# A change to a kernel

A Trainium2 kernel in raw Bass. Each change is traced through the code before it is run; then its result is given, and at the end why.

## The inputs

From the reference program:

~~~python
kernel_name = 'mk_xattn_ffn_d2_seqx_r8_412e62'
~~~

The reference program's inputs, by name, type and shape:

~~~text
x: float32 [8, 128, 256]
ctx_2048: float32 [8, 128, 256]
L0_xattn_encoding: float32 [2, 1, 1, 256, 8]
L0_xattn_Wq: float32 [128, 128]
L0_xattn_bq: float32 [128]
L0_xattn_Wk: float32 [128, 128]
L0_xattn_bk: float32 [128]
L0_xattn_Wv: float32 [128, 128]
L0_xattn_bv: float32 [128]
L0_xattn_Wm: float32 [128, 128]
L0_xattn_bm: float32 [128]
L0_ffn_router_weight: float32 [16, 256]
L0_ffn_e_bias: float32 [16]
L0_ffn_w_up: float32 [16, 256, 128]
L0_ffn_w_down: float32 [16, 128, 256]
L0_ffn_shared_up: float32 [256, 512]
L0_ffn_shared_down: float32 [512, 256]
L1_xattn_Wq: float32 [256, 256]
L1_xattn_Wk: float32 [256, 256]
L1_xattn_Wv: float32 [256, 256]
L1_ffn_W: float32 [256, 256]
L1_ffn_bias: float32 [256]
L1_ffn_rw1: float32 [64, 256]
L1_ffn_rb1: float32 [64]
L1_ffn_rw2: float32 [32, 64]
L1_ffn_rb2: float32 [32]
L1_ffn_A: float32 [16, 16, 256]
L1_ffn_B: float32 [16, 256, 16]
L1_ffn_gates: float32 [16]
~~~

## The kernel

This version passes the check below. Parts that the changes do not touch are left out, as marked.

~~~python
from contextlib import ExitStack
import numpy as np
import concourse.bass as bass
from concourse import mybir
F32 = mybir.dt.float32
BF16 = mybir.dt.bfloat16
I32 = mybir.dt.int32
ALU = mybir.AluOpType
ACT = mybir.ActivationFunctionType
AX_X = mybir.AxisListType.X
P = 128
NB = 8
# ... lines 13 to 24 left out
NE = 16
INTER = 128
SHARED = 512
NCH = NE + SHARED // INTER
# ... lines 29 to 34 left out
TILES = 2 * TOK // P + NE - 1
TILE_PAIRS = (TILES + 1) // 2
# ... lines 37 to 41 left out
        self.eng, self.sem, self.base, self.n = eng, sem, 0, 0
    def then(self, ins):
        self.n += 1
        ins.then_inc(self.sem, 1)
        self.eng.wait_ge(self.sem, self.base + self.n)
# ... lines 47 to 51 left out
def build(nc, t, out):
    with ExitStack() as ctx:
        def sb(name, shape, dt=F32):
            return ctx.enter_context(nc.sbuf_tensor(name, shape, dt))
        def sem(name):
            return ctx.enter_context(nc.semaphore(name))
        psum = ctx.enter_context(nc.psum_tensor("psum", [P, 8, 512], F32))
# ... lines 59 to 104 left out
        before = sb("before", [P, P], BF16)
# ... lines 106 to 115 left out
        weight = sb("weight", [P, 2, NB])
# ... lines 117 to 120 left out
        top = [sb(f"top{i}", [P, NB]) for i in range(2)]
# ... lines 122 to 185 left out
        y_free = sem("y_free")
# ... lines 187 to 198 left out
        owner_ready = sem("owner_ready")
# ... lines 200 to 211 left out
        k_out = [sem(f"k_out{i}") for i in range(NB)]
        k_fill = sem("k_fill")
        t_full = sem("t_full")
        t_done = sem("t_done")
        u_full = sem("u_full")
        w_done = sem("w_done")
        r_done = sem("r_done")
        s_done = sem("s_done")
        d_full = sem("d_full")
        y_out = sem("y_out")
        y_stored = [sem(f"y_stored{i}") for i in range(OUT_DEPTH)]
        gathered = [sem(f"gathered{i}") for i in range(NB)]
        xt_full = sem("xt_full")
        xt_free = sem("xt_free")
        wm_full = sem("wm_full")
        lg_full = sem("lg_full")
        lg_taken = sem("lg_taken")
        hot_ready = sem("hot_ready")
# ... lines 230 to 235 stand in the diff
        experts_added = sem("experts_added")
        dve_step = sem("dve_step")
        pool_step = sem("pool_step")
        def misc(u):
            return psum[:, 4 + (u % 3 if u < A_END else u % 2), :]
        def exp_buf(k):
            return psum[:, 2 * (k % 2):2 * (k % 2) + 2, :]
        def pv_bank(i):
            return psum[:, 6 + i, :]
        def ffn_x(b):
            return (qstk if b < NB // 2 else kstk)[2][:].rearrange("p k n -> p (k n)").bitcast(F32)[
                :, (b % 4) * D:(b % 4 + 1) * D]
        def f32_of(stack):
            return stack[:].rearrange("p k n -> p (k n)").bitcast(F32)
        def tile_x(n):
            k = n % IN_DEPTH
            return prob[k // 2][:, (k % 2) * 2 * D:(k % 2 + 1) * 2 * D]
        def tile_xT(n):
# ... lines 254 to 279 left out
        def owners_on(engine):
            return nc.values_load_multi_w_load_instructions(
                owner_i[0:1, 0:TILES], engines=[engine], min_val=0, max_val=NE - 1, bass_reorder=False,
                skip_runtime_bounds_check_because="counted from zero and clamped to the last expert on chip")[1]
# ... lines 284 to 322 left out
        N_SHARED = NCH - NE
# ... lines 324 to 344 left out
            return first_use(C_FIRST, c_uses, C_STEPS, c_flags, b)
        C_END = c_base(NB)
        D_USES = [("o",), ("dxT", 4), ("dxT", 5), ("dxT", 6), ("dxT", 7), ("dh", 1), ("dlg", 1)]
        def d_index(use):
            return C_END + D_USES.index(use)
        C_KINDS = ([use_[0] for use_ in C_PRO]
                   + [use_[0] for b_ in range(NB) for spot_ in range(2 * C_STEPS) for use_ in c_uses(spot_, *c_flags(b_))]
                   + [use_[0] for use_ in D_USES])
        def until(kinds, u):
            return len([x for x in C_KINDS[0:u - B_END + 1] if x in kinds])
        def wait_freed(eng, u):
            kind = C_KINDS[u - B_END]
            if kind == "v":
                eng.wait_ge(v_copied, until(("v",), u))
            elif kind == "xT":
                eng.wait_ge(x_copied, until(("xT",), u))
            else:
                eng.wait_ge(misc_free, B_END + until(("q", "qT", "o", "dxT", "dh", "dlg"), u))
        def xt_bank(b):
# ... lines 364 to 370 stand in the diff
            return 96 * (b // SETS + 1) + 16 * (b % SETS == 0)
        def ones_of(eng, par):
            halves = vt[par][:].rearrange("m a (g t j) r -> m (a g) t j r", g=2, t=2)
            eng.memset(halves[:, :, 0, :, 24:25], 1.0)
            eng.memset(halves[:, :, 1, :, 17:18], 1.0).then_inc(pv_free, 1)
        def add_factors(eng):
            eng.tensor_tensor(qk[:], rope_ab[:, 0], rope_ab[:, 1], ALU.add).then_inc(qk_ready, 1)
        def take_rest(eng, par):
            eng.tensor_tensor(qk_rest[:], qk[:], parts[par][:, :, 0, :], ALU.subtract).then_inc(rest_done, 1)
        def take_third(eng, par, tens=slice(0, 2)):
            eng.tensor_tensor(parts[par][:, tens, 2, :], qk_rest[:, tens, :], parts[par][:, tens, 1, :], ALU.subtract
                              ).then_inc(lo_done, 1)
        block = ctx.enter_context(nc.Block())
        @block.sync
        def _(sp):
            def by_channel(par, ten, first, n):
                return scr[par, ten].rearrange("(c t) n -> c t n", t=8)[:, first:first + n, :]
            x_rows = t["x"].rearrange("b p d -> p b d")
            sp.dma_start(xall[:, 0:FIRST, :], x_rows[:, 0:FIRST, :]).then_inc(x_in[0], 16)
# ... lines 390 to 397 left out
            def write_queries(src, par, done):
                for part, (first, n) in enumerate(((0, 3), (3, 2), (5, 1))):
                    sp.dma_start(by_channel(par, 0, first, n), src[:, part:part + 1, :].broadcast_to((P, n, D))
# ... lines 401 to 410 left out
            def first_to_dram():
                src = parts[0]
                sp.wait_ge(hi_done, 1)
                sp.dma_start(by_channel(0, 0, 0, 3), src[:, 0, 0:1, :].broadcast_to((P, 3, D))).then_inc(parts_out[0], 16)
                sp.dma_start(by_channel(0, 1, 0, 4)[:, 0:4:3, :], src[:, 1, 0:1, :].broadcast_to((P, 2, D))
# ... lines 416 to 418 left out
                sp.dma_start(by_channel(0, 0, 3, 2), src[:, 0, 1:2, :].broadcast_to((P, 2, D))).then_inc(parts_out[0], 16)
                sp.dma_start(by_channel(0, 1, 1, 4)[:, 0:4:3, :], src[:, 1, 1:2, :].broadcast_to((P, 2, D))
# ... lines 421 to 463 left out
            sp.dma_start(by_key[:, :, TERMS:8, :].rearrange("b c t n -> c b (t n)"),
                         by_channel(0, 1, TERMS, 2).rearrange("c t n -> c (t n)").unsqueeze(1).broadcast_to((P, NB, 2 * D))
# ... lines 466 to 473 left out
            def keys_c_to_dram(b):
                sp.wait_ge(k_lo, b // 2 + 1)
                for first, n in ((0, 3), (3, 2), (5, 1)):
                    sp.dma_start(by_key[b, :, first:first + n, :], k_parts(b // 2)[:, b % 2, 0:n, :]
                                 ).then_inc(k_out[b], 16)
# ... lines 479 to 493 left out
                sp.wait_ge(parts_c[b], 48)
                for half in range(2):
                    sp.dma_start(qstk[b % SETS][:, 4 * half:4 * half + 4, :], stack_rows(b % SETS, 0, half)
                                 ).then_inc(stack_c[b % SETS][half], 16)
            def load_pair(n):
                if n >= IN_DEPTH:
                    sp.wait_ge(t_full, n - IN_DEPTH + 1)
                sp.dma_start(used(tile_x(n), n).rearrange("p (t d) -> p t d", d=D), pair_rows(sorted_x, n)
                             ).then_inc(tile_in[n % IN_DEPTH], 16)
            def store_pair(n):
                sp.wait_ge(y_out, n + 1)
                sp.dma_start(pair_rows(sorted_y, n), used(tile_y(n), n).rearrange("p (t d) -> p t d", d=D)
                             ).then_inc(y_stored[n % OUT_DEPTH], 16)
            sp.wait_ge(st_full, NB * PAIRS)
            sp.wait_ge(k_scaled, CTX_PAIRS)
            sp.wait_ge(scattered, 16 * 2 * NB)
            for n in range(IN_DEPTH):
                load_pair(n)
            for n in range(TILE_PAIRS):
# ... lines 513 to 521 stand in the diff
                sp.wait_ge(k_out[b], 48)
            sp.wait_ge(k_fill, 16)
            sp.wait_ge(gathered[1], 32)
            for b in range(SETS):
                keys_c_from_dram(b)
            for b in range(NB):
                if b >= SETS:
                    keys_c_from_dram(b)
                queries_c_to_dram(b)
                queries_c_from_dram(b)
            for b in range(NB):
                sp.wait_ge(result, b + 1)
                sp.dma_start(out[b], xall[:, b, :]).then_inc(out_done, 16)
            sp.wait_ge(out_done, 16 * NB)
        @block.tensor
        def _(pe):
            def project(b, w, bank):
                src = xn[b % 2][:] if w == 0 else ctx_all[:, b, :]
                for r in range(2):
# ... lines 541 to 660 left out
                    if b == NB - 1 and spot in (12, 14):
                        turn_x(spot // 2 - 6)
            def transposes(blocks, bank):
                for n, blk in enumerate(blocks):
                    last = nc.tensor.transpose(bank[:, n * P:(n + 1) * P], blk, eye[:])
                last.then_inc(misc_full, 1)
            def up(c, g):
                n = c * N_SHARED + g
                if n >= 2:
                    pe.wait_ge(relu_done, n - 1)
                else:
                    pe.wait_ge(k_raw, n + 1)
                pe.wait_ge(xt_free, 4 * c + 4)
                for f in range(2):
                    last = nc.tensor.matmul(psum[:, n % 2, :], wup[:, f, NE + g, :],
                                            xnT[:, f, c * HALF:(c + 1) * HALF], start=(f == 0), stop=(f == 1))
                last.then_inc(h_full, 1)
            def down(c, g):
                n = c * N_SHARED + g
# ... lines 680 to 688 stand in the diff
                                            start=(g == 0 and j % 2 == 0), stop=(g == N_SHARED - 1),
                                            skip_group_check=True)
                if g == N_SHARED - 1:
                    last.then_inc(y_full, 1)
            def logits(b):
                pe.wait_ge(xt_free, b + 1)
                if b == 0:
                    pe.wait_ge(pv_free, NB + 2)
                for f in range(2):
                    last = nc.tensor.matmul(lg_bank[:, b * NE:(b + 1) * NE], xnT[:, f, b * P:(b + 1) * P], wr[:, f, :],
                                            start=(f == 0), stop=(f == 1))
                last.then_inc(lg_full, 1)
            def rank():
                pe.wait_ge(const_ready, 2)
                pe.wait_ge(hot_ready, 1)
                h16 = hot16[:].rearrange("p b e -> p (b e)")
                nc.tensor.matmul(rank_bank[:, 0:P], before[:], h16, start=True, stop=False, skip_group_check=True)
                for s in range(1, NB):
# ... lines 707 to 712 left out
            def turn_context(p):
                if p >= 2:
                    pe.wait_ge(cT_free, p - 1)
                else:
                    pe.wait_ge(xt_free, NB - 1 + p)
                for n in range(4):
                    last = nc.tensor.transpose(psum[:, 4 + p % 2, n * P:(n + 1) * P],
                                               ctx_all[:, 2 * p + n // 2, (n % 2) * P:(n % 2 + 1) * P], eye[:])
                last.then_inc(cT_full, 1)
            def project_keys(p):
                pe.wait_ge(cT_free, p + 1)
                for t_ in range(2):
                    for f in range(2):
                        last = nc.tensor.matmul(psum[:, p, t_ * D:(t_ + 1) * D],
                                                ctx_all[:, 2 * p + t_, f * P:(f + 1) * P], wc[:, f, D:2 * D],
                                                start=(f == 0), stop=(f == 1))
                last.then_inc(k_full, 1)
            def turn_keys(p):
# ... lines 731 to 736 stand in the diff
                last.then_inc(kT_full, 1)
            pe.wait_ge(ffn_in, FFN_IN)
            for b in range(2, NB - 1):
                turn_x(b)
            for b in range(3):
                logits(b)
            pe.wait_ge(o3_ready, NB)
            output(wm_bank).then_inc(wm_full, 1)
            for b in range(3, NB - 1):
                logits(b)
            turn_x(NB - 1)
            logits(NB - 1)
            pe.wait_ge(w2_in, 16 * 6)
            turn_context(0)
            turn_context(1)
            project_keys(0)
            turn_context(2)
            project_keys(1)
# ... lines 755 to 760 left out
            for n in range(2 * N_SHARED):
                down(n // N_SHARED, n % N_SHARED)
                if n + 2 < 2 * N_SHARED:
                    up((n + 2) // N_SHARED, (n + 2) % N_SHARED)
# ... lines 765 to 827 left out
            def turn(n):
                pe.wait_ge(tile_in[n % IN_DEPTH], 16 * times_of(n % IN_DEPTH, n + 1, IN_DEPTH))
                if n >= 2:
                    pe.wait_ge(t_done, n - 1)
                for t_ in range(len(tiles_of(n))):
                    for f in range(2):
                        last = nc.tensor.transpose(psum[:, 6 + n % 2, (2 * t_ + f) * P:(2 * t_ + f + 1) * P],
                                                   tile_x(n)[:, (2 * t_ + f) * P:(2 * t_ + f + 1) * P], eye[:])
                last.then_inc(t_full, 1)
            def tile_up(n):
                pe.wait_ge(t_done, n + 1)
                pe.wait_ge(w_done, n + 1)
                if n >= 2:
                    pe.wait_ge(r_done, n - 1)
                for t_ in range(len(tiles_of(n))):
                    for f in range(2):
                        last = nc.tensor.matmul(psum[:, n % 2, t_ * P:(t_ + 1) * P],
                                                tile_w(n, t_)[:, f * P:(f + 1) * P],
                                                tile_xT(n)[:, (2 * t_ + f) * P:(2 * t_ + f + 1) * P],
                                                start=(f == 0), stop=(f == 1))
                last.then_inc(u_full, 1)
            def tile_down(n, experts):
                pe.wait_ge(s_done, n + 1)
                if n >= 2:
                    pe.wait_ge(y_out, n - 1)
                for t_, tile in enumerate(tiles_of(n)):
                    w = wdn[:, bass.ds(experts[tile], 1), :].rearrange("p o d -> p (o d)")
# ... lines 855 to 874 stand in the diff
                if n >= 2:
                    wait_freed(pe, u - 2)
                c_use(kind, b, b % 2, misc(u), u)
            pe.wait_ge(r_done, TILE_PAIRS)
            pe.wait_ge(y_out, TILE_PAIRS)
            scores_c(0, 0, 0)
            def slot_c(b0, i, shape):
                b = b0 + 2 * i
                o, m, t2, pqk, late = flags = c_flags(shape)
                n = 0
                for spot in range(2 * C_STEPS):
                    step = spot // 2
                    if spot % 2:
                        pv_c(b, b0 % 2, step)
                    elif step < C_STEPS - 1:
                        scores_c(b, b % SETS, step + 1)
                    elif m:
                        scores_c(b + 1, (b + 1) % SETS, 0)
                    for kind, *what in c_uses(spot, *flags):
# ... lines 894 to 915 left out
            def wide(b):
                if b >= 4:
                    pe.wait_ge(result, b - 3)
                for f in range(2):
                    last = nc.tensor.matmul(psum[:, b % 4, :], xnT[:, f, b * P:(b + 1) * P], wd[:, f, :],
                                            start=(f == 0), stop=(f == 1))
                last.then_inc(wide_done, 1)
            def flip_wxa(b):
# ... lines 924 to 926 left out
                for f in range(2):
                    last = nc.tensor.transpose(psum[:, 6 + b % 2, f * P:(f + 1) * P], wxa[b % 4][:, f * P:(f + 1) * P],
                                               eye[:])
                last.then_inc(wt_full, 1)
            def delta(b):
                pe.wait_ge(wt_done, b + 1)
                for f in range(2):
                    last = nc.tensor.matmul(psum[:, b % 4, 0:D], wxaT[b % 2][:, f, :], wb[:, f, :],
# ... lines 935 to 968 left out
        def _(act):
# ... lines 970 to 994 left out
            def zero_rows(first, n):
                act.dma_start(sorted_x[first * P:(first + n) * P, :].rearrange("(t p) d -> p t d", p=P),
                              zero_row[:].unsqueeze(1).broadcast_to((P, n, D))).then_inc(zeros_out, 16)
# ... lines 998 to 1025 left out
            def activate(c, g):
                n = c * N_SHARED + g
                act.wait_ge(h_full, n + 1)
                nc.scalar.activation(rel[n % 2][:], psum[:, n % 2, :], ACT.Relu).then_inc(relu_done, 1)
# ... lines 1030 to 1037 left out
            act.wait_ge(lg_taken, 1)
            nc.scalar.activation(sc[:], sc[:], ACT.Exp, scale=-1.0).then_inc(sig_ready, 1)
            def square_keys(p):
                act.wait_ge(k_full, p + 1)
                nc.scalar.activation(k_squares(p), psum[:, p, :], ACT.Square).then_inc(k_squared, 1)
                nc.scalar.copy(k_flat(p), psum[:, p, :]).then_inc(k_raw, 1)
            def keys_hi(p):
                if p == 2:
                    act.wait_ge(scattered, 16 * 2 * NB)
                act.wait_ge(kT_full, p + 1)
                nc.scalar.copy(k_parts(p)[:, :, 0, :], psum[:, 4 + p % 2, :].rearrange("p (t n) -> p t n", t=2)
                               ).then_inc(k_hi, 1)
            def keys_mid(p):
                act.wait_ge(k_rest, p + 1)
                nc.scalar.copy(k_parts(p)[:, :, 1, :], qk_rest[:]).then_inc(k_mid, 1)
            def take_weights(n):
                if n >= 2:
                    act.wait_ge(u_full, n - 1)
                for t_, tile in enumerate(tiles_of(n)):
                    w = wup[:, :, bass.ds(experts[tile], 1), :].rearrange("p f o i -> p f (o i)")
                    last = nc.scalar.copy(tile_w(n, t_).rearrange("p (f i) -> p f i", f=2), w)
                last.then_inc(w_done, 1)
            for p in range(CTX_PAIRS):
                act.wait_ge(cT_full, p + 1)
                nc.scalar.copy(ctx_all[:, 2 * p:2 * p + 2, :].rearrange("p t n -> p (t n)"), psum[:, 4 + p % 2, :]
                               ).then_inc(cT_free, 1)
                if p >= 1:
                    square_keys(p - 1)
# ... lines 1066 to 1090 stand in the diff
            def first_parts_c(u, bank, par, gone):
                act.wait_ge(misc_full, u + 1)
                if gone is not None:
                    act.wait_ge(parts_c[gone], 48)
                nc.scalar.copy(parts[par][:, 0, 0, :], bank[:, 0:D]).then_inc(hi_done, 1)
            def second_parts_c(u, par):
                wait_freed(act, u)
                nc.scalar.copy(parts[par][:, 0, 1, :], qk_rest[:, 0, :]).then_inc(mid_done, 1)
            def take_values_c(b, u, bank):
                act.wait_ge(misc_full, u + 1)
                if b >= 2:
                    act.wait_ge(pv_done, NB * QUADS + (b - 1) * C_STEPS)
                nc.scalar.copy(vt[b % 2][:].rearrange("m a h r -> m (a h) r")[:, :, 8:16],
                               bank[:, 0:D].rearrange("m (h d) -> m h d", d=HD)).then_inc(v_copied, 1)
            def take_x_c(u, bank):
                act.wait_ge(misc_full, u + 1)
                nc.scalar.copy(xT1[:], bank[:, 0:D].rearrange("p (f n) -> p f n", f=2)).then_inc(x_copied, 1)
            for n, (kind, b) in enumerate(C_PRO):
                u = B_END + n
# ... lines 1110 to 1159 left out
            def take_wxa(b):
# ... lines 1161 to 1163 left out
                nc.scalar.copy(wxaT[b % 2][:], psum[:, 6 + b % 2, 0:D].rearrange("p (f n) -> p f n", f=2)
# ... lines 1165 to 1173 left out
        def _(pool):
# ... lines 1175 to 1199 left out
            def normalize(b):
                nc.gpsimd.tensor_scalar(xn[b % 2][:], xall[:, b, :], nmean[:, b:b + 1], rstd[:, b:b + 1],
                                        ALU.add, ALU.mult).then_inc(xn_ready, 1)
            def divide(b):
# ... lines 1204 to 1209 left out
                for g in range(2):
                    last = nc.gpsimd.tensor_tensor(
                        o[:, g], cells[:, g, :, 0:2 * HD].rearrange("p n (t d) -> p n t d", d=HD),
                        by[:, g].unsqueeze(3).broadcast_to((P, 8, 2, HD)), ALU.mult)
# ... lines 1214 to 1255 left out
            pool.wait_ge(slots_ready, 1)
# ... lines 1257 to 1264 left out
                pool.wait_ge(k_mid, p + 1)
                nc.gpsimd.tensor_tensor(k_parts(p)[:, :, 2, :], qk_rest[:], k_parts(p)[:, :, 1, :], ALU.subtract
                                        ).then_inc(k_lo, 1)
            def third_c(b):
                pool.wait_ge(mid_done, NB + b + 1)
                take_third(nc.gpsimd, b % 2, 0)
            for r in range(OUT_DEPTH):
                pool.wait_ge(y_stored[r], 16 * times_of(r, TILE_PAIRS, OUT_DEPTH))
            for b in range(6):
                gather(b)
            third_c(0)
            for b in (6, 7):
                gather(b)
            def add_experts(b):
                pool.wait_ge(gathered[b], 32)
                for k in range(2):
                    steps.then(nc.gpsimd.tensor_scalar(gather_buf(b, k), gather_buf(b, k), weight[:, k, b:b + 1], 1.0,
                                                       ALU.mult, ALU.mult))
                steps.then(nc.gpsimd.tensor_tensor(gather_buf(b, 0), gather_buf(b, 0), gather_buf(b, 1), ALU.add))
# ... lines 1284 to 1289 stand in the diff
            for b in range(NB - 2, NB):
                third_c(b)
        @block.vector
        def _(dve):
            steps = Steps(dve, dve_step)
            def rsqrt(o, var, scale, eps, n, work=None):
                v, a = work or (rs_v[:, 0:n], rs_a[:, 0:n])
                steps.then(nc.vector.tensor_scalar(v, var, scale * ROOT_GAIN ** 2,
                                                   eps if not isinstance(eps, float) else eps * ROOT_GAIN ** 2,
                                                   ALU.mult, ALU.add))
                steps.then(nc.vector.tensor_scalar(o.bitcast(I32), v.bitcast(I32), -0.5, float(RSQRT_GUESS),
                                                   ALU.mult, ALU.add))
                for gain in (1.0, STEP_GAIN):
                    steps.then(nc.vector.tensor_tensor(a, o, v, ALU.mult))
                    steps.then(nc.vector.tensor_tensor(a, a, o, ALU.mult))
                    steps.then(nc.vector.scalar_tensor_tensor(out=a, in0=a, scalar=-10 / 3 * gain, in1=a,
                                                              op0=ALU.add, op1=ALU.mult))
                    steps.then(nc.vector.scalar_tensor_tensor(out=o, in0=a, scalar=5.0 * gain ** 2, in1=o,
                                                              op0=ALU.add, op1=ALU.mult))
# ... lines 1309 to 1320 left out
            def normalize(b, par):
                nc.vector.tensor_scalar(xn[par][:], xall[:, b, :], mv[:, b, 0:1], rstd[:, b:b + 1] if isinstance(b, int)
                                        else rstd[:, bass.ds(b, 1)], ALU.subtract, ALU.mult).then_inc(xn_ready, 1)
# ... lines 1324 to 1331 left out
            def factors(ten, bank):
                for r in range(2):
                    last = nc.vector.scalar_tensor_tensor(
                        out=rope_ab[:, r, ten, :], in0=bank[:, r * D:(r + 1) * D],
                        scalar=cols[:, 2 * ten + r:2 * ten + r + 1], in1=rope[:, r, :], op0=ALU.add, op1=ALU.mult)
# ... lines 1337 to 1369 left out
            nc.vector.tensor_copy(fill[:, 1, 0], cols[:, 7:8].broadcast_to((P, D))).then_inc(fill_set, 1)
            dve.wait_ge(rope_in, 16)
            steps.then(nc.vector.tensor_scalar(rope[:, 1, :], rope[:, 1, :], cols[:, 6:7], None, ALU.mult))
            for use in PROLOGUE:
# ... lines 1374 to 1385 left out
                else:
# ... lines 1387 to 1400 left out
                    if (kind, b) == ("q", 1):
                        norm_stats(FIRST, NB - FIRST, 4)
                        normalize(2, 0)
                        nc.vector.tensor_scalar(nmean[:], mv[:, :, 0], -1.0, None, ALU.mult).then_inc(stats_ready, 1)
# ... lines 1405 to 1455 left out
            def spread(small, big, n):
                return small.unsqueeze(2).broadcast_to((P, big, n))
            def pick(hot_o, peak, v, groups, n):
                num = rows[:, 3 * NE:3 * NE + n] if n == NE else rows[:, 4 * NE - n:4 * NE]
                num = num.unsqueeze(1).broadcast_to((P, groups, n))
                th = hot_t[:].rearrange("p b e -> p (b e)")[:, 0:groups * n].rearrange("p (b e) -> p b e", e=n)
                low = top_i[:, 0:groups]
                steps.then(nc.vector.tensor_reduce(peak.unsqueeze(2), v, AX_X, ALU.max))
                steps.then(nc.vector.tensor_tensor(th, v, spread(peak, groups, n), ALU.is_equal))
                steps.then(nc.vector.tensor_tensor(th, th, num, ALU.mult))
                steps.then(nc.vector.tensor_reduce(low.unsqueeze(2), th, AX_X, ALU.min))
                steps.then(nc.vector.tensor_tensor(hot_o, num, spread(low, groups, n), ALU.is_equal))
            def drop(v, hot_i):
                steps.then(nc.vector.scalar_tensor_tensor(out=v, in0=hot_i, scalar=-3.0e38, in1=v,
                                                          op0=ALU.mult, op1=ALU.add))
# ... lines 1471 to 1479 left out
            nc.vector.tensor_tensor(sc[:], lg_bank.rearrange("p (b e) -> p b e", e=NE), spread(rstd[:], NB, NE), ALU.mult
                                    ).then_inc(lg_taken, 1)
            nc.vector.tensor_tensor(inv_var[:], rstd[:], rstd[:], ALU.mult)
# ... lines 1483 to 1485 left out
            steps.then(nc.vector.tensor_tensor(sel_s[:], sc[:], rows[:, 0:NE].unsqueeze(1).broadcast_to(
# ... lines 1487 to 1491 left out
            steps.then(nc.vector.tensor_reduce(gsum[:].rearrange("p b g -> p (b g)").unsqueeze(2),
                                               pair_sum[:], AX_X, ALU.max))
            other = gsum[:].unsqueeze(2).broadcast_to((P, NB, 4, 4))
            own = gsum[:].unsqueeze(3).broadcast_to((P, NB, 4, 4))
            before_me = earlier[:].unsqueeze(1).broadcast_to((P, NB, 4, 4))
# ... lines 1497 to 1499 left out
            steps.then(nc.vector.tensor_tensor(beats[:, 1], beats[:, 1], before_me, ALU.mult))
            steps.then(nc.vector.tensor_tensor(beats[:, 0], beats[:, 0], beats[:, 1], ALU.add))
            steps.then(nc.vector.tensor_reduce(gsum[:].rearrange("p b g -> p (b g)").unsqueeze(2),
                                               beats[:, 0].rearrange("p b g j -> p (b g) j"), AX_X, ALU.add))
            steps.then(nc.vector.tensor_scalar(gsum[:], gsum[:], 2.0, None, ALU.is_lt))
            steps.then(nc.vector.tensor_tensor(
                s4, s4, spread(gsum[:].rearrange("p b g -> p (b g)"), NB * 4, 4), ALU.mult))
            pick(hot[0][:], top[0][:], sel_s[:], NB, NE)
            drop(sel_s[:], hot[0][:])
            pick(hot[1][:], top[0][:], sel_s[:], NB, NE)
# ... lines 1510 to 1519 left out
            steps.then(nc.vector.scalar_tensor_tensor(
                out=hot_t[:], in0=page_end[:, 0:NE].unsqueeze(1).broadcast_to((P, NB, NE)), scalar=float(P),
                in1=ahead, op0=ALU.mult, op1=ALU.add))
            steps.then(nc.vector.tensor_tensor(picked[:], hot_all[:], hot_t[:].unsqueeze(1).broadcast_to(per),
                                               ALU.mult))
            steps.then(nc.vector.tensor_reduce(slot_f[:].unsqueeze(2),
                                               picked[:].rearrange("p k b e -> p (k b) e"), AX_X, ALU.add))
            nc.vector.tensor_copy(slots[:], slot_f[:]).then_inc(slots_ready, 1)
            ends = page_end[0:1, 1:NE + 1].unsqueeze(1).broadcast_to((1, TILES, NE))
            lot = lgT[0:1, 0:TILES * NE].rearrange("p (t e) -> p t e", e=NE)
            steps.then(nc.vector.tensor_tensor(lot, page_no[0:1], ends, ALU.is_ge))
            steps.then(nc.vector.tensor_reduce(owner[0:1, 0, :].unsqueeze(2), lot, AX_X, ALU.add))
            nc.vector.tensor_scalar(owner_i[0:1, :], owner[0:1, 0, :], float(NE - 1), None, ALU.min
                                    ).then_inc(owner_ready, 1)
            dve.wait_ge(slots_ready, 1)
            def expert_weights():
                per = [P, 2, NB, NE]
                steps.then(nc.vector.tensor_tensor(picked[:], hot_all[:], sc[:].unsqueeze(1).broadcast_to(per),
                                                   ALU.mult))
                steps.then(nc.vector.tensor_reduce(weight[:].rearrange("p k b -> p (k b)").unsqueeze(2),
                                                   picked[:].rearrange("p k b e -> p (k b) e"), AX_X, ALU.add))
                steps.then(nc.vector.tensor_tensor(top[0][:], weight[:, 0], weight[:, 1], ALU.add))
# ... lines 1542 to 1559 stand in the diff
            def take_tile_y(n):
                dve.wait_ge(d_full, n + 1)
                if n >= OUT_DEPTH:
                    dve.wait_ge(y_stored[n % OUT_DEPTH], 16 * times_of(n % OUT_DEPTH, n, OUT_DEPTH))
                nc.vector.tensor_copy(used(tile_y(n), n), used(psum[:, 2 + n % 2, :], n)).then_inc(y_out, 1)
            def add_experts(first, n):
                for b in range(first, first + n):
                    dve.wait_ge(gathered[b], 32)
                for k in range(2):
                    for b in range(first, first + n):
                        last = nc.vector.scalar_tensor_tensor(
                            out=xall[:, b, :], in0=gather_buf(b, k), scalar=weight[:, k, b:b + 1], in1=xall[:, b, :],
                            op0=ALU.mult, op1=ALU.add)
                    steps.then(last)
            def attend_norm(first, n):
                if first < 4:
                    add_experts(first, n)
                else:
                    dve.wait_ge(experts_added, first - 3)
# ... lines 1579 to 1582 left out
                if first > 3:
                    nc.vector.tensor_scalar(nmean[:, first:first + 1], mv[:, first:first + 1, 0], -1.0, None, ALU.mult
                                            ).then_inc(mean_ready, 1)
                steps.then(nc.vector.tensor_scalar(eps_v[:, first:first + n], mv[:, first:first + n, 1],
                                                   RMS_EPS * ROOT_GAIN ** 2, RMS_EPS * LN_EPS * ROOT_GAIN ** 2,
                                                   ALU.mult, ALU.add))
# ... lines 1589 to 1593 left out
            def reduce_keys(p):
                dve.wait_ge(k_squared, p + 1)
                return nc.vector.tensor_reduce(rope_ab[:, 0, 1, 64 * p:64 * p + 64].unsqueeze(2), heads(k_squares(p)),
                                               AX_X, ALU.add)
            def scale_keys(p):
                dve.wait_ge(k_raw, p + 1)
                nc.vector.tensor_tensor(heads(k_flat(p)), heads(k_flat(p)), rope_ab[:, 0, 0, 64 * p:64 * p + 64
                                        ].unsqueeze(2).broadcast_to((P, 64, HD)), ALU.mult).then_inc(k_scaled, 1)
            def rest_keys(p):
                dve.wait_ge(k_hi, p + 1)
                if p:
                    dve.wait_ge(k_lo, p)
                nc.vector.tensor_tensor(qk_rest[:], psum[:, 4 + p % 2, :].rearrange("p (t n) -> p t n", t=2),
                                        k_parts(p)[:, :, 0, :], ALU.subtract).then_inc(k_rest, 1)
            def c_use(kind, par, bank, b):
                if kind == "q":
                    dve.wait_ge(sq_done, b + 1)
                    steps.then(nc.vector.tensor_reduce(ss[:, 0:32].unsqueeze(2), heads(sq[:, 0:D]), AX_X, ALU.add))
                    rsqrt(rs[:, 0:32], ss[:, 0:32], 1.0 / HD, eps_v[:, b:b + 1], 32)
                    nc.vector.tensor_tensor(heads(qkn[:, 0]), heads(bank[:, 0:D]),
                                            rs[:, 0:32].unsqueeze(2).broadcast_to((P, 32, HD)), ALU.mult
# ... lines 1615 to 1624 left out
            def divide_c(b, i):
                dve.wait_ge(pv_done, NB * QUADS + b * C_STEPS + 2 * (i + 1))
                nc.vector.transpose(pvT[:], pv_bank(i)).then_inc(pv_free, 1)
                dve.wait_ge(pv_free, NB + 2 * b + i + 3)
                cells = pvT[:].rearrange("p (x r) -> p x r", r=32)
                steps.then(nc.vector.reciprocal(den[:, 0:16], cells[:, :, HD]))
                steps.then(nc.vector.tensor_tensor(
                    o2[:, i * P:(i + 1) * P].rearrange("p (n g d) -> p g n d", n=4, d=HD),
                    cells[:, :, 0:HD].rearrange("p (g n) d -> p g n d", g=4),
                    den[:, 0:16].rearrange("p (g n) -> p g n", g=4).unsqueeze(3).broadcast_to((P, 4, 4, HD)), ALU.mult))
                if i == 1:
                    nc.vector.transpose(o3[:], o2[:]).then_inc(o3_ready, 1)
            def c_pro(use):
                n = C_PRO.index(use)
                dve.wait_ge(misc_full, B_END + n + 1)
                c_use(use[0], use[1] % 2, misc(B_END + n), use[1])
            for p in range(CTX_PAIRS - 1):
                reduce_keys(p)
            steps.then(reduce_keys(CTX_PAIRS - 1))
# ... lines 1644 to 1661 stand in the diff
            center(1, 1)
            c_pro(("q", 0))
            c_pro(("qT", 0))
            attend_norm(2, 1)
            dve.wait_ge(x_copied, 1)
            center(2, 0)
            c_pro(("q", 1))
            c_pro(("qT", 1))
            attend_norm(3, 1)
            dve.wait_ge(x_copied, 2)
            center(3, 1)
            c_pro(("q", 2))
            c_pro(("qT", 2))
            attend_norm(4, 1)
            c_pro(("q", 3))
            def d_use(kind, n, bank):
                if kind == "dxT":
                    nc.vector.tensor_copy(xnT[:, :, n * P:(n + 1) * P],
                                          bank[:, 0:D].rearrange("p (f n) -> p f n", f=2)).then_inc(misc_free, 1)
                    if n % 4 < 2:
                        normalize(n + 2, n % 2)
                elif kind == "dh":
# ... lines 1684 to 1687 left out
                    nc.vector.tensor_tensor(eh[:], eh[:], zh[:], ALU.mult).then_inc(misc_free, 1)
                else:
                    lg = sel_s[:, 0:4, :]
                    h0, h1 = hot[0][:, 0:4, :], hot[1][:, 0:4, :]
                    for q in range(2):
                        row = rows[:, (q + 1) * NE:(q + 2) * NE].unsqueeze(1).broadcast_to((P, 4, NE))
                        src = bank[:, 0:4 * NE].rearrange("p (b e) -> p b e", e=NE) if q == 0 else lg
                        steps.then(nc.vector.tensor_tensor(lg, src, row, ALU.add))
                    pick(h0, top[0][:, 0:4], lg, 4, NE)
                    drop(lg, h0)
                    pick(h1, top[1][:, 0:4], lg, 4, NE)
                    nc.vector.tensor_tensor(top_i[:, 0:4], top[1][:, 0:4], top[0][:, 0:4], ALU.subtract
# ... lines 1700 to 1704 left out
            def weights_of(c):
                h0, h1 = hot[0][:, 0:4, :], hot[1][:, 0:4, :]
                dve.wait_ge(egap_done, c + 1)
                steps.then(nc.vector.tensor_scalar(top[0][:, 0:4], top_i[:, 0:4], 1.0, None, ALU.add))
                steps.then(nc.vector.reciprocal(top[0][:, 0:4], top[0][:, 0:4]))
                steps.then(nc.vector.tensor_tensor(top[1][:, 0:4], top_i[:, 0:4], top[0][:, 0:4], ALU.mult))
                steps.then(nc.vector.tensor_tensor(h0, h0, spread(top[0][:, 0:4], 4, NE), ALU.mult))
                steps.then(nc.vector.tensor_tensor(h1, h1, spread(top[1][:, 0:4], 4, NE), ALU.mult))
# ... lines 1713 to 1753 left out
            def weigh(b):
# ... lines 1755 to 1757 left out
                nc.vector.tensor_tensor(wxa[b % 4][:].rearrange("p (e r) -> p e r", e=NE),
                                        psum[:, b % 4, D:2 * D].rearrange("p (e r) -> p e r", e=NE),
                                        spread(comb[:, b, :], NE, D // NE), ALU.mult).then_inc(wxa_done, 1)
            def add_bias(b):
                steps.then(nc.vector.tensor_tensor(xall[:, b, :], xall[:, b, :], rows[:, 4 * NE:4 * NE + D], ALU.add))
            def finish(b):
                dve.wait_ge(delta_done, b + 1)
                nc.vector.tensor_tensor(xall[:, b, :], psum[:, b % 4, 0:D], xall[:, b, :], ALU.add
# ... lines 1766 to 1793 left out
def layouts(inp):
# ... lines 1795 to 1834 left out
    t = {"wr": blocks(a["L0_ffn_router_weight"].T), "rows": np.broadcast_to(row, (P, row.size)),
# ... lines 1836 to 1851 left out
~~~

## The check

Each version is built for the chip and then run in the instruction-level simulator with its race detector on. The run must end, and the outputs must be finite and agree with the reference within bounds. A version can fail by a data race, a semaphore race, a deadlock, NaN or inf, wrong values, a read of memory that it has not written, or a refusal by the build. The simulator fills memory that was never written with NaN and refuses most reads of bytes that still belong to an earlier tile.

## Change 1, to the kernel above

~~~diff
--- before.py
+++ after.py
@@ -230,6 +230,7 @@
         rank_full = sem("rank_full")
         k_raw = sem("k_raw")
         slots_ready = sem("slots_ready")
+        weights_ready = sem("weights_ready")
         v_copied = sem("v_copied")
         x_copied = sem("x_copied")
         mean_ready = sem("mean_ready")
@@ -364,7 +365,7 @@
             return psum[:, 4 + b % 2, :]
         wm_bank, lg_bank, rank_bank = psum[:, 6, 0:D], psum[:, 7, 0:NB * NE], psum[:, 6, 0:P + NE]
         def y_banks(y):
-            return psum[:, 2:4, :] if y % 2 == 0 else psum[:, 6:8, :]
+            return psum[:, 2:4, :] if y % 2 == 0 else psum[:, 4:6, :]
         def stack_rows(par, ten, half):
             return scr[par, ten].rearrange("(k r) n -> r k n", r=P)[:, 4 * half:4 * half + 4, :]
         def parts_count(b):
@@ -513,9 +514,9 @@
                 if n + IN_DEPTH < TILE_PAIRS:
                     load_pair(n + IN_DEPTH)
                 store_pair(n)
-                if n in (3, 7, 11, 14):
+                if n in (5, 9, 12, 15):
                     for b in range(2):
-                        keys_c_to_dram(2 * ((n + 1) // 4 - 1 + n // 14) + b)
+                        keys_c_to_dram(2 * ((n - 5) // 3) + b)
             for r in range(OUT_DEPTH):
                 sp.wait_ge(y_stored[r], 16 * times_of(r, TILE_PAIRS, OUT_DEPTH))
             for b in range(NB):
@@ -680,9 +681,6 @@
                 pe.wait_ge(a_done, n + 1)
                 if n == 0:
                     pe.wait_ge(k_raw, CTX_PAIRS)
-                if n == N_SHARED:
-                    pe.wait_ge(lg_taken, 1)
-                    pe.wait_ge(slots_ready, 1)
                 for j in range(4):
                     last = nc.tensor.matmul(y_banks(c)[:, j // 2, (j % 2) * D:(j % 2 + 1) * D],
                                             act2[n % 2][:, j * P:(j + 1) * P], wdn[:, NE + g, :],
@@ -731,6 +729,8 @@
                 pe.wait_ge(k_scaled, p + 1)
                 if p >= 2:
                     pe.wait_ge(k_rest, p - 1)
+                else:
+                    pe.wait_ge(y_free, 2)
                 for n in range(4):
                     last = nc.tensor.transpose(psum[:, 4 + p % 2, n * P:(n + 1) * P], k_flat(p)[:, n * P:(n + 1) * P],
                                                eye[:])
@@ -855,20 +855,22 @@
                     last = nc.tensor.matmul(psum[:, 2 + n % 2, t_ * D:(t_ + 1) * D],
                                             act2[n % 2][:, t_ * P:(t_ + 1) * P], w, start=True, stop=True)
                 last.then_inc(d_full, 1)
+            pe.wait_ge(lg_taken, 1)
+            pe.wait_ge(slots_ready, 1)
+            turn(0)
+            turn(1)
             pe.wait_ge(owner_ready, 1)
             experts = owners_on(mybir.EngineType.PE)
-            turn_keys(0)
-            turn_keys(1)
-            pe.wait_ge(y_free, 2)
-            for n in range(-2, TILE_PAIRS):
+            tile_up(0)
+            pe.wait_ge(y_free, 1)
+            for n in range(TILE_PAIRS):
                 if n + 2 < TILE_PAIRS:
                     turn(n + 2)
-                if 0 <= n + 1 < TILE_PAIRS:
+                if n + 1 < TILE_PAIRS:
                     tile_up(n + 1)
-                if n >= 0:
-                    tile_down(n, experts)
-                if n in (4, 7):
-                    turn_keys(2 + n // 7)
+                tile_down(n, experts)
+                if n in (1, 2, 5, 8):
+                    turn_keys((n + 1) // 3 + n // 2 % 2)
             pe.wait_ge(k_rest, CTX_PAIRS)
             for n, (kind, b) in enumerate(C_PRO):
                 u = B_END + n
@@ -1066,25 +1068,23 @@
             square_keys(CTX_PAIRS - 1)
             for n in range(2 * N_SHARED):
                 activate(n // N_SHARED, n % N_SHARED)
-            act.wait_ge(owner_ready, 1)
-            experts = owners_on(mybir.EngineType.Activation)
-            take_weights(0)
-            keys_hi(0)
+                if n == 2:
+                    act.wait_ge(owner_ready, 1)
+                    experts = owners_on(mybir.EngineType.Activation)
+                if n in (4, 5):
+                    take_weights(n - 4)
             for n in range(TILE_PAIRS):
-                if n + 1 < TILE_PAIRS:
+                if 2 <= n + 1 < TILE_PAIRS:
                     take_weights(n + 1)
                 wide = len(tiles_of(n)) * P
                 act.wait_ge(u_full, n + 1)
                 nc.scalar.activation(rel[n % 2][:, 0:wide], psum[:, n % 2, 0:wide], ACT.Relu).then_inc(r_done, 1)
                 act.wait_ge(r_done, n + 1)
                 nc.scalar.activation(act2[n % 2][:, 0:wide], rel[n % 2][:, 0:wide], ACT.Square).then_inc(s_done, 1)
-                if n == 0:
-                    keys_mid(0)
-                    keys_hi(1)
-                if n in (3, 7, 10):
-                    keys_mid((n + 1) // 4 + n // 10)
-                if n in (5, 8):
-                    keys_hi(2 + n // 8)
+                if n in (5, 8, 10, 13):
+                    keys_mid({5: 0, 8: 1, 10: 2, 13: 3}[n])
+                if n in (3, 4, 7, 11):
+                    keys_hi({3: 0, 4: 1, 7: 2, 11: 3}[n])
             def squares(b, u, bank):
                 act.wait_ge(misc_full, u + 1)
                 nc.scalar.activation(sq[:, 0:D], bank[:, 0:D], ACT.Square).then_inc(sq_done, 1)
@@ -1284,6 +1284,7 @@
                 nc.gpsimd.tensor_tensor(xall[:, b, :], gather_buf(b, 0), xall[:, b, :], ALU.add
                                         ).then_inc(experts_added, 1)
             third_c(1)
+            pool.wait_ge(weights_ready, 1)
             for b in range(4, NB):
                 add_experts(b)
                 third_c(b - 2)
@@ -1542,18 +1543,20 @@
                 steps.then(nc.vector.tensor_scalar(top[0][:], top[0][:], 1e-20, None, ALU.add))
                 steps.then(nc.vector.reciprocal(top[1][:], top[0][:]))
                 steps.then(nc.vector.tensor_tensor(top[1][:], top[1][:], inv_var[:], ALU.mult))
-                steps.then(nc.vector.tensor_tensor(weight[:], weight[:], top[1][:].unsqueeze(1).broadcast_to((P, 2, NB)),
-                                                   ALU.mult))
+                nc.vector.tensor_tensor(weight[:], weight[:], top[1][:].unsqueeze(1).broadcast_to((P, 2, NB)),
+                                        ALU.mult).then_inc(weights_ready, 1)
+                dve.wait_ge(weights_ready, 1)
             dve.wait_ge(w2_in, 16 * 6)
             steps.then(nc.vector.tensor_scalar(nrb1[:, 1:2], nrb1[:, 0:1], -1.0, None, ALU.mult))
-            def add_shared(c):
+            def add_shared(c, first=0, n=4):
                 dve.wait_ge(y_full, c + 1)
-                for j in range(4):
+                for j in range(first, first + n):
                     b = 4 * c + j
                     last = nc.vector.scalar_tensor_tensor(
                         out=xall[:, b, :], in0=y_banks(c)[:, j // 2, (j % 2) * D:(j % 2 + 1) * D],
                         scalar=inv_var[:, b:b + 1], in1=xall[:, b, :], op0=ALU.mult, op1=ALU.add)
-                last.then_inc(y_free, 1)
+                if first + n == 4:
+                    last.then_inc(y_free, 1)
             def take_turned(n):
                 dve.wait_ge(t_full, n + 1)
                 nc.vector.tensor_copy(used(tile_xT(n), n), used(psum[:, 6 + n % 2, :], n)).then_inc(t_done, 1)
@@ -1644,18 +1647,18 @@
             rsqrt(rope_ab[:, 0, 0, :], rope_ab[:, 0, 1, :], 1.0 / HD, RMS_EPS, D, (qk[:, 0, :], qk[:, 1, :]))
             for p in range(CTX_PAIRS):
                 scale_keys(p)
-            for c in range(2):
-                add_shared(c)
-            dve.wait_ge(y_free, 2)
-            expert_weights()
-            rest_keys(0)
+            add_shared(0)
             for n in range(TILE_PAIRS + 2):
                 if n < TILE_PAIRS:
                     take_turned(n)
+                if n in (1, 2):
+                    add_shared(1, 2 * n - 2, 2)
                 if n >= 2:
                     take_tile_y(n - 2)
-                if n in (4, 8, 11):
-                    rest_keys(n // 4 + n // 11)
+                if n in (5, 8, 10, 13):
+                    rest_keys({5: 0, 8: 1, 10: 2, 13: 3}[n])
+            dve.wait_ge(y_free, 2)
+            expert_weights()
             attend_norm(0, 1)
             center(0, 0)
             attend_norm(1, 1)
~~~

### Trace

1. The diff, hunk by hunk.
- A new semaphore `weights_ready`.
- `y_banks(1)` moves from PSUM banks 6-7 to 4-5.
- SP: the `keys_c_to_dram` trips become n = 5, 9, 12, 15, with a new index formula.
- PE `down`: the waits on `lg_taken` and `slots_ready` at n == N_SHARED go.
- PE `turn_keys`: p < 2 gains `y_free` ≥ 2 (banks 4-5).
- PE main part: those two waits come back before `turn(0)`, then `turn(1)`, `tile_up(0)`, `y_free` ≥ 1; the loop runs from 0, with `turn_keys` at n in (1, 2, 5, 8).
- ACT: the owners and `take_weights(0)`, `take_weights(1)` move into the activate loop; `keys_hi` and `keys_mid` get new trips.
- Pool: a wait on `weights_ready` before the `add_experts` loop over b = 4..7.
- DVE: `expert_weights` ends in `weights_ready`; `add_shared` takes a range; the order of `add_shared`, `rest_keys` and `expert_weights` changes.

2. Constants. With NB = 8 batches of P = 128 rows, TOK is taken as 1024 (its line is left out), so TILES = 16 + 15 = 31 and TILE_PAIRS = 16. The old trip `n in (3, 7, 11, 14)` and the old loop fit 16 pairs. N_SHARED = 512 // 128 = 4. CTX_PAIRS is 4: four pairs cover eight batches.

3. `y_banks(1)` in banks 4-5: does `down(1, 0)` write while something still reads there? The last earlier users are `turn_context(p)`, writing bank `4 + p % 2`, and the ACT copy that raises `cT_free`. The copy for p = 3 comes before `square_keys(3)` on ACT, and `down(0, 0)` waits `k_raw` ≥ CTX_PAIRS, raised by ACT after that copy. ACT is strict FIFO by the Trainium skill's PSUM page, and `project_keys(3)` itself waits `cT_free` ≥ 4. Closed.

4. Removed waits on banks 6-7. `lg_bank` is bank 7, `rank_bank` bank 6. `down(1, ·)` no longer touches them; the next writers are `turn(0)` (bank 6) and `turn(1)` (bank 7), which stand after `pe.wait_ge(lg_taken, 1)` and `pe.wait_ge(slots_ready, 1)`. `slots_ready` follows the DVE's use of the ranks in its own chain. The call of `rank()` is in left-out lines, but the old wait in `down(1, 0)` already required it before that point. No conflict appears.

5. `tile_down(0)` writes bank 2 and waits `y_free` ≥ 1, raised by the last instruction of `add_shared(0)`, which reads banks 2-3. `tile_up(0)` writes bank 0, last read by `activate` with n = 6; `down` for n = 6 and 7 waited `a_done` ≥ 7 and 8, whose producer lines are left out but which feeds from `rel`. Nothing printed breaks this.

6. SP index, `2 * ((n - 5) // 3) + b`: n = 5 gives 0, 9 gives 4 // 3 = 1, 12 gives 7 // 3 = 2, 15 gives 10 // 3 = 3. All eight batches are covered once.

7. PE index, `turn_keys((n + 1) // 3 + n // 2 % 2)`. `//` and `%` bind alike, left to right, so the second term is (n // 2) % 2.
- n = 1: 2 // 3 = 0, plus 0 % 2 = 0, gives 0.
- n = 2: 3 // 3 = 1, plus 1 % 2 = 1, gives 2.
- n = 5: 6 // 3 = 2, plus 2 % 2 = 0, gives 2.
- n = 8: 9 // 3 = 3, plus 4 % 2 = 0, gives 3.
The calls are 0, 2, 2, 3. Pair 1 is never turned and pair 2 is turned twice. What do the waits of the early `turn_keys(2)` do?

8. `turn_keys(2)` at PE trip n = 2 waits `k_scaled` ≥ 3, which DVE has raised before `add_shared(0)`, and then, since p >= 2, `pe.wait_ge(k_rest, p - 1)`, that is `k_rest` ≥ 1. The printed incrementer is `rest_keys`, in `.then_inc(k_rest, 1)`.

9. Where is the first `rest_keys`? In the DVE loop, `if n in (5, 8, 10, 13)`, so at DVE trip 5, after `take_turned(5)`. That call waits `dve.wait_ge(t_full, n + 1)` = 6. `t_full` is raised once per `turn`. Before PE's `turn_keys(2)` at n = 2, the turns issued are 0 and 1 ahead of the loop, 2 at n = 0, 3 at n = 1 and 4 at n = 2: five. `turn(5)` is issued at PE n = 3, behind the blocked wait.

10. Do all engines reach that point? PE n = 0: `turn(2)` needs `t_done` 1, `tile_up(1)` needs `t_done` 2 and `w_done` 2, `tile_down(0)` needs `s_done` 1. PE n = 1: `tile_up(2)` needs `t_done` 3 and `r_done` 1; `turn_keys(0)` needs `y_free` 2, which DVE trip 2 raises in `add_shared(1, 2, 2)` ahead of `take_tile_y(0)`. `y_full` 2 is already there, since all the `down` calls precede. PE n = 2: `turn(4)`, `tile_up(3)`, `tile_down(2)` with `y_out` 1 from DVE trip 2. These clear.

11. The block. DVE passes trips 3 and 4 (`t_full` 4 and 5; `take_tile_y(1)` and `(2)` with `d_full` 2 and 3) at furthest, then waits for `t_full` 6. PE waits for `k_rest` 1. ACT runs n = 3, does `keys_hi(0)` on `kT_full` 1, then waits for `u_full` 5, which `tile_up(4)` would raise at PE n = 3. Could ACT or SP free either? Neither issues `turn` nor `rest_keys`. The cycle is PE → `k_rest` → DVE → `t_full` → PE, on every schedule.

12. Remaining places. With pair 1 properly turned, `keys_hi(1)` at ACT n = 4 would want `kT_full` 2, which is also behind the blocked PE. `weights_ready` has one increment and waits of 1 on DVE and Pool, with `weight` complete before Pool multiplies it. `add_shared(1, 0, 2)` raises nothing and the second half raises `y_free` once. The aliases of `tile_w`, `tile_xT` and `tile_y` are in left-out lines, so the earlier `take_weights(0)` cannot be checked for overlap.

13. Weighing. The printed lines support no race ahead of the stall; an unseen alias is the only rival. The index at n = 2 yields 2 in place of 1 and brings in a `k_rest` wait whose producer sits behind a turn that PE has not issued. The stall is certain and comes before any output is stored, so wrong keys never get compared. The forecast is a deadlock.

Verdict before the run: it deadlocks (chance of passing: 2 in 100).

### Result

The version deadlocked.

~~~text
DeadlockException: Deadlock detected!
simulate(): machine quiescent with 24 timeline(s) still parked — deadlock:
  core 0 I-1961: parked on SemWait { wait: SyncWait { sync_type: semaphore, id: 191, ant_name: Some("k_rest"), wait_mode: sem_ge_imm, wait_value: Some(1), wait_reg: None }, receive_overhead_ns: 29 }
  core 0 I-254: parked on SemWait { wait: SyncWait { sync_type: semaphore, id: 210, ant_name: Some("y_out"), wait_mode: sem_ge_imm, wait_value: Some(4), wait_reg: None }, receive_overhead_ns: 0 }
  core 0 I-3661: parked on SemWait { wait: SyncWait { sync_type: semaphore, id: 205, ant_name: Some("u_full"), wait_mode: sem_ge_imm, wait_value: Some(5), wait_reg: None }, receive_overhead_ns: 8 }
  core 0 I-4409: parked on SemWait { wait: SyncWait { sync_type: semaphore, id: 192, ant_name: Some("k_mid"), wait_mode: sem_ge_imm, wait_value: Some(1), wait_reg: None }, receive_overhead_ns: 35 }
[cut]
~~~

## Trying a fix

Steps 7 to 11 found it: the early `turn_keys(2)` parks PE on `k_rest` 1. In the cut message, SP lacks `y_out` 4, ACT `u_full` 5 and Pool `k_mid` 1, all downstream. Only the extra index term is wrong; `(n + 1) // 3` gives 0, 1, 2, 3.

~~~diff
--- before.py
+++ after.py
@@ -871,5 +871,5 @@
                 tile_down(n, experts)
                 if n in (1, 2, 5, 8):
-                    turn_keys((n + 1) // 3 + n // 2 % 2)
+                    turn_keys((n + 1) // 3)
             pe.wait_ge(k_rest, CTX_PAIRS)
             for n, (kind, b) in enumerate(C_PRO):
~~~

Pair 1 is turned at PE trip 2 without a `k_rest` wait. Pairs 2 and 3 wait for `k_rest` 1 and 2 at trips 5 and 8; `turn(5)` and `turn(8)`, issued at trips 3 and 6, let DVE reach those rests. ACT, Pool and SP trips follow in order. The remaining risk is a hidden race through left-out aliases of `tile_w`, `k_parts` or the inputs of the later `expert_weights`. Chance of passing: 86 in 100.

The patched version passed the check.

The pass confirms the index cure: each pair is turned once, at the trips the change set, with no wait added and nothing of the change given up. It also meets the forecast's worry about left-out aliases as far as the check reaches; the patched version was not run on a chip. SP's trip formula, `2 * ((n - 5) // 3) + b`, already covers all batches.

## Why change 1 failed

The deciding rule is in the code: an engine that runs in order cannot pass a wait whose increment depends on an instruction further down its own stream. The Trainium skill's page on hangs names an unsatisfiable set of semaphore waits as a cause; a chip would hang too (not run).

Before the change, `turn_keys(0)` and `turn_keys(1)` stood ahead of the PE loop and `rest_keys(0)` ahead of the DVE loop, so pair 2, at trip 4, waited on an increment that needed no turn of a tile pair.

The trace in hindsight. The forecast was right. Step 7 decided it by evaluating the index at every trip; steps 8 to 11 closed the cycle, and their counts hold against the code.

Step 12 is false in "With pair 1 properly turned, `keys_hi(1)` at ACT n = 4 would want `kT_full` 2, which is also behind the blocked PE". With pair 1 turned at trip 2, `turn_keys(1)` waits for `y_free` ≥ 2, already met, PE does not block, and `kT_full` reaches 2.

Step 2 rested on an unprinted TOK, and step 5 on the left-out producer of `a_done`. The pass of the patched version settles for the check the moved banks of steps 3 to 5 and the unseen aliases of step 12.

To carry over. When a change alters a list of trips or the index formula used at them, evaluate the formula at every listed trip, check that each item occurs as often as it should, and then follow each wait that the resulting index selects to the instruction that raises its semaphore.
